# Earlier x prefetch for chunk 3 in the idle output buffer, with the start-up work of rounds 0 and 1 reordered

A Trainium2 kernel in raw Bass, reviewed for correctness before it was run.

## The reference

~~~python
import numpy as np
import jax
import jax.numpy as jnp
def _softmax(x, axis=-1):
    return jax.nn.softmax(x, axis=axis)
def _gelu(x):
    return jax.nn.gelu(x, approximate=True)
def _silu(x):
    return jax.nn.silu(x)
def _sigmoid(x):
    return jax.nn.sigmoid(x)
def _layernorm(x, axis=-1, eps=1e-05):
    m = jnp.mean(x, axis=axis, keepdims=True)
    v = jnp.var(x, axis=axis, keepdims=True)
    return (x - m) / jnp.sqrt(v + eps)
def _scatter_add(tgt, idx, src, axis=0):
    return tgt.at[idx].add(src)
def _segment_sum(src, seg, n):
    return jax.ops.segment_sum(src, seg, n)
kernel_name = 'mk_seq_postln_d1_jaxref_r4_e7b352'
def setup_inputs(seed: int=0):
    np.random.seed(seed)
    _w = jnp.asarray
    def _L0_attn_setup():
        import jax, jax.numpy as jnp
        import numpy as np
        import math
        B, T, C = (64, 128, 256)
        LAYER_ID, N_LAYER = (6, 12)
        def _wkv(w, u, k, v):
            b, t, c = k.shape
            def step(carry, kv):
                aa, bb, pp = carry
                kt, vt = kv
                ww = u + kt
                q = jnp.maximum(pp, ww)
                e1 = jnp.exp(pp - q)
                e2 = jnp.exp(ww - q)
                y = (e1 * aa + e2 * vt) / (e1 * bb + e2)
                ww2 = pp + w
                q2 = jnp.maximum(ww2, kt)
                e1 = jnp.exp(ww2 - q2)
                e2 = jnp.exp(kt - q2)
                return ((e1 * aa + e2 * vt, e1 * bb + e2, q2), y)
            init = (jnp.zeros((b, c), k.dtype), jnp.zeros((b, c), k.dtype), jnp.full((b, c), -1e+38, k.dtype))
            _, ys = jax.lax.scan(step, init, (jnp.swapaxes(k, 0, 1), jnp.swapaxes(v, 0, 1)))
            return jnp.swapaxes(ys, 0, 1)
        key = jax.random.key(seed)
        k1, k2, k3, k4, k5 = jax.random.split(key, 5)
        r01 = LAYER_ID / N_LAYER
        r10 = 1.0 - r01
        i = jnp.arange(C, dtype=jnp.float32)
        ddd = i / C
        time_decay = -5.0 + 8.0 * (i / (C - 1)) ** (0.7 + 1.3 * r01)
        zigzag = ((jnp.arange(C) + 1) % 3 - 1).astype(jnp.float32) * 0.5
        time_first = jnp.full((C,), math.log(0.3), jnp.float32) + zigzag
        time_mix_k = (ddd ** r10).reshape(1, 1, C)
        time_mix_v = (ddd ** r10 + 0.3 * r01).reshape(1, 1, C)
        time_mix_r = (ddd ** (0.5 * r10)).reshape(1, 1, C)
        x = jax.random.normal(k1, (B, T, C), jnp.float32)
        Wk = jax.random.normal(k2, (C, C), jnp.float32) * 0.02
        Wv = jax.random.normal(k3, (C, C), jnp.float32) * 0.02
        Wr = jax.random.normal(k4, (C, C), jnp.float32) * 0.02
        Wo = jax.random.normal(k5, (C, C), jnp.float32) * 0.02
        return {'x': x, 'time_decay': time_decay, 'time_first': time_first, 'time_mix_k': time_mix_k, 'time_mix_v': time_mix_v, 'time_mix_r': time_mix_r, 'Wk': Wk, 'Wv': Wv, 'Wr': Wr, 'Wo': Wo}
    _L0_attn_in = _L0_attn_setup()
    def _L0_ffn_setup():
        import jax, jax.numpy as jnp
        import numpy as np
        DIM = 256
        HIDDEN = 768
        SCALE = 1.0 / 127.0
        def _dequant(w_int, dtype):
            return w_int.astype(dtype) * jnp.asarray(SCALE, dtype)
        key = jax.random.key(seed)
        k_x, k_g, k_u, k_d = jax.random.split(key, 4)
        x = jax.random.normal(k_x, (4, 512, DIM), dtype=jnp.float32)
        w_gate = jax.random.randint(k_g, (HIDDEN, DIM), -127, 128, dtype=jnp.int32)
        w_up = jax.random.randint(k_u, (HIDDEN, DIM), -127, 128, dtype=jnp.int32)
        w_down = jax.random.randint(k_d, (DIM, HIDDEN), -127, 128, dtype=jnp.int32)
        return {'x': x, 'w_gate': w_gate, 'w_up': w_up, 'w_down': w_down}
    _L0_ffn_in = _L0_ffn_setup()
    _d = {'L0_attn_x': _L0_attn_in['x'], 'L0_attn_time_decay': _L0_attn_in['time_decay'], 'L0_attn_time_first': _L0_attn_in['time_first'], 'L0_attn_time_mix_k': _L0_attn_in['time_mix_k'], 'L0_attn_time_mix_v': _L0_attn_in['time_mix_v'], 'L0_attn_time_mix_r': _L0_attn_in['time_mix_r'], 'L0_attn_Wk': _L0_attn_in['Wk'], 'L0_attn_Wv': _L0_attn_in['Wv'], 'L0_attn_Wr': _L0_attn_in['Wr'], 'L0_attn_Wo': _L0_attn_in['Wo'], 'L0_ffn_w_gate': _L0_ffn_in['w_gate'], 'L0_ffn_w_up': _L0_ffn_in['w_up'], 'L0_ffn_w_down': _L0_ffn_in['w_down']}
    _x0 = _d['L0_attn_x']
    _d['L0_attn_x'] = jax.random.normal(jax.random.fold_in(jax.random.key(seed), 1), (1, 4096, 256), dtype=_x0.dtype)
    del _x0
    return _d
def reference(L0_attn_x, L0_attn_time_decay, L0_attn_time_first, L0_attn_time_mix_k, L0_attn_time_mix_v, L0_attn_time_mix_r, L0_attn_Wk, L0_attn_Wv, L0_attn_Wr, L0_attn_Wo, L0_ffn_w_gate, L0_ffn_w_up, L0_ffn_w_down):
    def _L0_attn_ref(x, time_decay, time_first, time_mix_k, time_mix_v, time_mix_r, Wk, Wv, Wr, Wo):
        import jax, jax.numpy as jnp
        import numpy as np
        import math
        B, T, C = (64, 128, 256)
        LAYER_ID, N_LAYER = (6, 12)
        def _wkv(w, u, k, v):
            b, t, c = k.shape
            def step(carry, kv):
                aa, bb, pp = carry
                kt, vt = kv
                ww = u + kt
                q = jnp.maximum(pp, ww)
                e1 = jnp.exp(pp - q)
                e2 = jnp.exp(ww - q)
                y = (e1 * aa + e2 * vt) / (e1 * bb + e2)
                ww2 = pp + w
                q2 = jnp.maximum(ww2, kt)
                e1 = jnp.exp(ww2 - q2)
                e2 = jnp.exp(kt - q2)
                return ((e1 * aa + e2 * vt, e1 * bb + e2, q2), y)
            init = (jnp.zeros((b, c), k.dtype), jnp.zeros((b, c), k.dtype), jnp.full((b, c), -1e+38, k.dtype))
            _, ys = jax.lax.scan(step, init, (jnp.swapaxes(k, 0, 1), jnp.swapaxes(v, 0, 1)))
            return jnp.swapaxes(ys, 0, 1)
        xx = jnp.pad(x, ((0, 0), (1, 0), (0, 0)))[:, :-1]
        xk = x * time_mix_k + xx * (1.0 - time_mix_k)
        xv = x * time_mix_v + xx * (1.0 - time_mix_v)
        xr = x * time_mix_r + xx * (1.0 - time_mix_r)
        k = jnp.einsum('btc,dc->btd', xk, Wk)
        v = jnp.einsum('btc,dc->btd', xv, Wv)
        sr = jax.nn.sigmoid(jnp.einsum('btc,dc->btd', xr, Wr))
        w = -jnp.exp(time_decay)
        rwkv = sr * _wkv(w, time_first, k, v)
        return jnp.einsum('btc,dc->btd', rwkv, Wo)
    def _L0_ffn_ref(x, w_gate, w_up, w_down):
        import jax, jax.numpy as jnp
        import numpy as np
        DIM = 256
        HIDDEN = 768
        SCALE = 1.0 / 127.0
        def _dequant(w_int, dtype):
            return w_int.astype(dtype) * jnp.asarray(SCALE, dtype)
        wg = _dequant(w_gate, x.dtype)
        wu = _dequant(w_up, x.dtype)
        wd = _dequant(w_down, x.dtype)
        gate = jnp.einsum('bsd,hd->bsh', x, wg)
        up = jnp.einsum('bsd,hd->bsh', x, wu)
        h = jax.nn.silu(gate) * up
        return jnp.einsum('bsh,dh->bsd', h, wd)
    x = L0_attn_x
    x = _layernorm(x + _L0_attn_ref(x, L0_attn_time_decay, L0_attn_time_first, L0_attn_time_mix_k, L0_attn_time_mix_v, L0_attn_time_mix_r, L0_attn_Wk, L0_attn_Wv, L0_attn_Wr, L0_attn_Wo), axis=-1)
    x = _layernorm(x + _L0_ffn_ref(x, L0_ffn_w_gate, L0_ffn_w_up, L0_ffn_w_down), axis=-1)
    return x
_drawn_inputs = setup_inputs
def setup_inputs(seed=0):
    import zlib
    import numpy as np
    out = dict(_drawn_inputs(seed))
    spreads = {}
    factors = {'L0_attn_time_first': 8.0,
     'L0_attn_time_mix_k': 8.0,
     'L0_attn_time_mix_v': 5.546,
     'L0_attn_time_mix_r': 8.0,
     'L0_attn_Wk': 8.0,
     'L0_attn_Wr': 8.0}
    for name, (base, spread) in spreads.items():
        noise = np.random.default_rng([zlib.crc32(name.encode()), seed]).standard_normal(out[name].shape)
        drawn = base * np.exp(spread * noise) if base else spread * noise
        out[name] = jnp.asarray(drawn.astype(out[name].dtype))
    for name, factor in factors.items():
        out[name] = (out[name] * factor).astype(out[name].dtype)
    return out
~~~

## The kernel before

This version passed the check below.

Parts that the change does not touch are left out, as marked.

~~~python
import concourse.bass as bass
from concourse import mybir
from contextlib import ExitStack
def rwkv_swiglu_kernel(nc: bass.Bass, xT: bass.AP, x: bass.AP, params: bass.AP, wk: bass.AP, wv: bass.AP,
                       wr: bass.AP, wo: bass.AP, wg: bass.AP, wu: bass.AP, wd: bass.AP, out: bass.AP):
    f32 = mybir.dt.float32
    f32r = mybir.dt.float32r
    i32 = mybir.dt.int32
    ALU = mybir.AluOpType
    ACT = mybir.ActivationFunctionType
    P = 128
    T, C = x.shape
    H = wd.shape[0]
    N = 512
    NC = T // N + 1
    CH = C // P
    NT = N // P
    NM = H // P
    NP = NM - 2
    NH = 3
    SCALE = 1.0 / 127.0
    EPS = 1e-5
    EXACT = 4096.0
    START = -1e38
    DECAY, FIRST, MIX = 0, 1, 2
    K, V, R = range(3)
    IN_NEW, IN_OLD, OUT = range(3)
    NW = 3
    CAP = 30.0
# ... lines 30 to 33 left out
    with ctx:
        def sb(name, shape, dt=f32):
            return ctx.enter_context(nc.sbuf_tensor(name, shape, dt))
        def ps(name, shape):
            return ctx.enter_context(nc.psum_tensor(name, shape, f32))
        def sem(name):
            return ctx.enter_context(nc.semaphore(name))
# ... lines 41 to 77 left out
        rwkv = sb("rwkv", [P, CH, N])
        res1 = sb("res1", [P, NT, C])
        stats1 = sb("stats1", [P, NT, 6])
        mv1 = sb("mv1", [P, NT, 2])
        lnv1 = sb("lnv1", [P, NT])
        rstd1 = sb("rstd1", [P, NT])
        shift1 = sb("shift1", [P, NT])
        x1 = sb("x1", [P, NT, C])
        x1_last = xt0[:, :, 0:C]
        res2_last = mix[:, 1, K, :, 0:C]
        y_last = mix[:, 1, V, :, 0:C]
        x1hi = sb("x1hi", [P, CH, N], f32r)
        x1lo = sb("x1lo", [P, CH, N], f32r)
        act = sb("act", [P, 2, N])
        hid = sb("hid", [P, NH, N])
        dx0 = act[:, 0, :].rearrange("p (h n) -> p h n", h=CH)
        mix0 = hid[:, :, :].rearrange("p i (h n) -> p i h n", h=CH)
        hhi = sb("hhi", [P, NM, N], f32r)
        hlo = sb("hlo", [P, NM, N], f32r)
        res2 = sb("res2", [P, NT, C])
        stats2 = sb("stats2", [P, NT, 6])
        mv2 = sb("mv2", [P, NT, 2])
        lnv2 = sb("lnv2", [P, NT])
        rstd2 = sb("rstd2", [P, NT])
        shift2 = sb("shift2", [P, NT])
        y = sb("y", [P, NT, C])
        bank_a = ps("bank_a", [P, 2, N])
        bank_b = ps("bank_b", [P, 2, N])
        bank_c = ps("bank_c", [P, 2, N])
        bank_d = ps("bank_d", [P, 2, N])
        attn = bank_b[:, :, :].rearrange("p b (n c) -> p (b n) c", c=C)
        ffn = bank_a[:, :, :].rearrange("p b (n c) -> p (b n) c", c=C)
        par_in = sem("par_in")
        wk_in = sem("wk_in")
        wv_in = sem("wv_in")
        wr_in = sem("wr_in")
        wo_in = sem("wo_in")
        wg_in = sem("wg_in")
# ... lines 116 to 125 left out
        ident_zero = sem("ident_zero")
        ident_ready = sem("ident_ready")
        state_zero = sem("state_zero")
        wg_ready = sem("wg_ready")
        wu_ready = sem("wu_ready")
        wd_ready = sem("wd_ready")
        ffn_w_f32_ready = sem("ffn_w_f32_ready")
        squares_ready = sem("squares_ready")
        squares_max_ready = sem("squares_max_ready")
        out_of_range_ready = sem("out_of_range_ready")
# ... lines 136 to 190 left out
        shift2_ready = sem("shift2_ready")
        y_ready = sem("y_ready")
        y_last_ready = sem("y_last_ready")
        block = ctx.enter_context(nc.Block())
        def first(c):
            return isinstance(c, int) and c == 0
        def last(c):
            return isinstance(c, int) and c == NC - 1
        def steps(c):
            return N // 2 if isinstance(c, int) and c in (0, NC - 1) else N
        def start(c):
            return 0 if first(c) else c * N - N // 2
        def x1_of(c):
            return x1_last if last(c) else x1
        def gate_bank(c):
            return bank_c if last(c) else bank_a
        def up_bank(c):
            return bank_d if last(c) else bank_b
        def halved(c):
            return N // steps(c)
        def place(c, i):
            return (1, 0, 2)[i] if isinstance(c, int) and c == 2 else i
        @block.sync
        def _(sp):
            def rows(c):
                return bass.ds(0 if first(c) else c * NT - NT // 2, steps(c) // P)
            def load_xt(c):
                if isinstance(c, int) and c == 2:
                    sp.wait_ge(last_steps_done, 1)
                elif not (isinstance(c, int) and c == 1):
                    sp.wait_ge(mixed, (c - 2) * (3 * CH))
                sp.dma_start(xt[:, :, 0:steps(c) + 1],
                             xT_v[:, :, bass.ds(start(c), steps(c) + 1)]).then_inc(xt_in, 16)
            def load_xrow(c):
                if not first(c):
                    sp.wait_ge(res1_ready, c * 2)
                sp.dma_start(xrow[:, 0:steps(c) // P, :],
                             x_v[:, rows(c), :]).then_inc(xrow_in, 16)
            def store(c):
                sp.wait_ge(y_ready, c * NT + NT)
                sp.dma_start(out_v[:, rows(c), :], y[:, 0:steps(c) // P, :]).then_inc(stored, 16)
            def store_half(c, b):
                sp.wait_ge(y_ready, c * NT + 2 * b + 2)
                sp.dma_start(out_v[:, bass.ds(c * NT - NT // 2 + 2 * b, 2), :],
                             y[:, 2 * b:2 * b + 2, :]).then_inc(stored, 16)
            def store_last():
                c = NC - 1
                sp.wait_ge(y_last_ready, steps(c) // P)
                sp.dma_start(out_v[:, rows(c), :], y_last[:, :, :]).then_inc(stored, 16)
            sp.dma_start(xt0[:, :, :], xT_v[:, :, 0:steps(0) + 1]).then_inc(xt0_in, 16)
            sp.dma_start(wkT[:, :, :], wk.rearrange("(h p) d -> p h d", p=P)).then_inc(wk_in, 16)
            load_xt(1)
            sp.dma_start(wg_i[:, :, :], wg.rearrange("(h p) n -> p h n", p=P)).then_inc(wg_in, 16)
            sp.dma_start(wu_i[:, :, :], wu.rearrange("(h p) n -> p h n", p=P)).then_inc(wu_in, 16)
            sp.dma_start(wd_i[:, :, :], wd.rearrange("(m p) c -> p m c", p=P)).then_inc(wd_in, 16)
            sp.dma_start(woT[:, :, :], wo.rearrange("(h p) d -> p h d", p=P)).then_inc(wo_in, 16)
            load_xrow(0)
            load_xt(2)
            load_xrow(1)
            load_xt(3)
            load_xrow(2)
            load_xt(4)
            def store_and_loads(j):
                store(j - 2)
                load_xrow(j + 1)
                load_xt(j + 3)
            store_and_loads(2)
            with sp.Fori(3, NC - 4) as j:
                store_and_loads(j)
            store_and_loads(NC - 4)
            store(NC - 5)
            load_xrow(NC - 2)
            store(NC - 4)
            load_xrow(NC - 1)
            store(NC - 3)
            store_half(NC - 2, 0)
            store_half(NC - 2, 1)
            store_last()
            sp.wait_ge(stored, 16 * (NC + 1))
        @block.gpsimd
        def _(pool):
            def diff(c, h):
                if h == 0:
                    pool.wait_ge(xt_in, c * 16)
                n = steps(c)
                nc.gpsimd.tensor_tensor(dx[:, h, 0:n], xt[:, h, 1:n + 1], xt[:, h, 0:n],
                                        ALU.subtract).then_inc(dx_ready, 1)
            def mixing(c, s, i, h):
                pool.wait_ge(dx_scaled, (c - 1) * (3 * CH) + (place(c, i) * CH + h + 1))
                n = steps(c)
                nc.gpsimd.tensor_tensor(mix[:, s, i, h, 0:n], mix[:, s, i, h, 0:n], xt[:, h, 0:n],
                                        ALU.add).then_inc(mixed, 1)
            def den_sum(c, h):
                pool.wait_ge(bb_ready, c * CH + (h + 1))
                pool.wait_ge(wts_ready, c * (NW * CH) + (NW * h + NW))
                pool.wait_ge(rwkv_ready, c)
                n = steps(c)
                nc.gpsimd.tensor_tensor(den[:, h, 0:n], wts[:, OUT, h, 0:n], state[:, 1, h, 0:n],
                                        ALU.add).then_inc(den_ready, 1)
            def out_arg(c, h):
                pool.wait_ge(gap_ready, c * CH + (h + 1))
                n = steps(c)
                nc.gpsimd.tensor_scalar(wts[:, OUT, h, 0:n], gap[:, h, 0:n], par[:, FIRST, h:h + 1], CAP, ALU.add,
                                        ALU.min).then_inc(out_arg_ready, 1)
            def carry_max(c):
                pool.wait_ge(gap_ready, (c - 1) * CH + CH)
                n = steps(c - 1)
                nc.gpsimd.tensor_copy(pmax[:, :, 0:1], pmax[:, :, n:n + 1]).then_inc(pmax_carried, 1)
            def carry_state(c):
                pool.wait_ge(num_ready_dve, c)
                n = steps(c - 1)
                nc.gpsimd.tensor_copy(state[:, :, :, 0:1], state[:, :, :, n:n + 1]).then_inc(state_carried, 1)
            def low_part(c, m):
                pool.wait_ge(hhi_ready, c * NM + (m + 1))
                if not first(c):
                    pool.wait_ge(ffn_ready, c * 2)
                n = steps(c)
                nc.gpsimd.tensor_tensor(hlo[:, m, 0:n], hid[:, m % NH, 0:n], hhi[:, m, 0:n].bitcast(f32),
                                        ALU.subtract).then_inc(hlo_ready, 1)
            def mix_chunk(c, s, which=range(3)):
                for i in which:
                    for h in range(CH):
# ... lines 313 to 316 left out
            def round_(j, s, ffn, ahead):
# ... lines 318 to 320 left out
                if ffn:
                    for m in range(NP):
                        if m == 2 and j == 1:
                            mix_chunk(2, 0, [V])
                        low_part(j - 1, m)
                if j == 1:
                    mix_chunk(2, 0, [K, R])
                if not last(j):
                    carry_state(j + 1)
                if ahead:
                    pool.wait_ge(rwkv_ready, j + 1)
                    diffs(j + 2)
                    mix_chunk(j + 2, s)
                if not last(j):
                    out_arg(j + 1, 0)
                    out_arg(j + 1, 1)
                    if not last(j + 1):
                        carry_max(j + 2)
            nc.gpsimd.memset(ident[:, :], 0.0).then_inc(ident_zero, 1)
            pool.wait_ge(ident_zero, 1)
            nc.gpsimd.affine_select(out=ident[:, :], in_=ident[:, :], compare_op=ALU.not_equal, fill=1.0, base=0,
                                    pattern=[[-1, P]], channel_multiplier=1).then_inc(ident_ready, 1)
            for h in range(CH):
                pool.wait_ge(r0_scaled, h + 1)
                nc.gpsimd.tensor_tensor(mix0[:, R, h, :], mix0[:, R, h, :], xt0[:, h, 0:steps(0)],
                                        ALU.add).then_inc(r0_mixed, 1)
            pool.wait_ge(par_in, 16)
            out_arg(0, 0)
            diffs(1)
            out_arg(0, 1)
            carry_max(1)
            pool.wait_ge(rwkv_ready, 1)
            for w_out, w_int, w_in, w_ready in ((wg_r, wg_i, wg_in, wg_ready), (wu_r, wu_i, wu_in, wu_ready),
                                                (wd_r, wd_i, wd_in, wd_ready)):
                pool.wait_ge(w_in, 16)
                nc.gpsimd.tensor_copy(w_out[:, :, :], w_int[:, :, :]).then_inc(w_ready, 1)
            out_arg(1, 0)
            out_arg(1, 1)
# ... lines 359 to 361 left out
            diffs(2)
            pool.wait_ge(wide_ready, 1)
            any_wide = pool.value_load(wide[0:1, 0:1], min_val=0, max_val=1)
            with pool.If(any_wide == 1):
                pool.wait_ge(squares_ready, 6)
                pool.wait_ge(wg_ready, 1)
                pool.wait_ge(wu_ready, 1)
                for w_int, w_f32 in ((wg_i, wg_f), (wu_i, wu_f), (wd_i, wd_f)):
                    nc.gpsimd.tensor_copy(w_f32, w_int[:, :, :]).then_inc(ffn_w_f32_ready, 1)
            round_(1, 1, True, True)
            round_(2, 0, True, True)
# ... lines 373 to 379 left out
        def _(sc):
            def weight(c, i, h):
                if i == OUT:
                    sc.wait_ge(out_arg_ready, c * CH + (h + 1))
                else:
                    sc.wait_ge(args_ready, c * (2 * CH) + (h * 2 + i + 1))
                n = steps(c)
                nc.scalar.activation(wts[:, i, h, 0:n], wts[:, i, h, 0:n], ACT.Exp,
                                     scale=-1.0 if i == IN_OLD else 1.0).then_inc(wts_ready, 1)
            def scale_dx(c, s, i, h):
                sc.wait_ge(dx_ready, (c - 1) * CH + (h + 1))
                if not (isinstance(c, int) and c < 3):
                    sc.wait_ge([k_ready, v_ready, r_ready][i], (c - 1) * CH)
                n = steps(c)
                nc.scalar.activation(mix[:, s, i, h, 0:n], dx[:, h, 0:n], ACT.Copy,
                                     scale=par[:, MIX + i, h:h + 1]).then_inc(dx_scaled, 1)
            def scale_chunk(c, s, which=range(3)):
                for i in which:
                    for h in range(CH):
                        scale_dx(c, s, i, h)
            def norm1(c):
                if last(c):
                    return
                sc.wait_ge(shift1_ready, c + 1)
                sc.wait_ge(x1T_ready, c * CH)
                sc.wait_ge(res2_ready, c * 2)
                for q in range(steps(c) // P):
                    nc.scalar.activation(x1_of(c)[:, q, :], res1[:, q, :], ACT.Identity, bias=shift1[:, q:q + 1],
                                         scale=rstd1[:, q:q + 1]).then_inc(x1_ready, halved(c))
            def norm2(c, rows):
                if 0 in rows:
                    sc.wait_ge(shift2_ready, c + 1)
                    if not first(c):
                        sc.wait_ge(stored, c * 16)
                for q in rows:
                    nc.scalar.activation(y[:, q, :], res2[:, q, :], ACT.Identity, bias=shift2[:, q:q + 1],
                                         scale=rstd2[:, q:q + 1]).then_inc(y_ready, halved(c))
            def log_den(c):
                sc.wait_ge(den_ready, c * CH + CH)
                n = steps(c)
                nc.scalar.activation(den[:, :, 0:n], den[:, :, 0:n], ACT.Ln, scale=2.0).then_inc(ln_ready, 1)
            def reciprocal(c):
                sc.wait_ge(ln_ready, c + 1)
                n = steps(c)
                nc.scalar.activation(den[:, :, 0:n], den[:, :, 0:n], ACT.Exp, scale=-1.0).then_inc(rec_ready, 1)
            def receptance(c):
                sc.wait_ge(r_ready, c * CH + CH)
                if not first(c):
# ... lines 428 to 430 left out
            def rstd(c, mv, lnv, rs, mv_ready, lnv_ready, rstd_ready):
                sc.wait_ge(mv_ready, c * NT + NT)
                nt = steps(c) // P
                nc.scalar.activation(lnv[:, 0:nt], mv[:, 0:nt, 1], ACT.Ln, bias=eps[:, 0:1]).then_inc(lnv_ready, 1)
                sc.wait_ge(lnv_ready, c + 1)
                nc.scalar.activation(rs[:, 0:nt], lnv[:, 0:nt], ACT.Exp, scale=-0.5).then_inc(rstd_ready, 1)
            def x1_high(c, h):
# ... lines 438 to 440 left out
                n = steps(c)
                nc.scalar.activation(x1hi[:, h, 0:n], bank_b[:, h, 0:n], ACT.Copy).then_inc(x1hi_ready, 1)
            def silu(c, m):
                sc.wait_ge(gate_ready, c * NM + (m + 1))
# ... lines 445 to 448 left out
                                     scale=SCALE).then_inc(act_ready, 1)
            def hid_high(c, m):
                sc.wait_ge(hid_ready, c * NM + (m + 1))
                if not first(c):
                    sc.wait_ge(ffn_ready, c * 2)
                n = steps(c)
                nc.scalar.activation(hhi[:, m, 0:n], hid[:, m % NH, 0:n], ACT.Copy).then_inc(hhi_ready, 1)
            def round_(j, s, ahead, nxt):
                sc.preload_act_table_set("silu_and_others")
                row_at = {1: 0, 2: 1, 3: 2, 4: 3} if not (isinstance(j, int) and j < 2) else {}
                for m in range(NM):
                    silu(j - 1, m)
                    if m == 0:
                        receptance(j)
                    if m in (1, 2) and isinstance(j, int) and j == 1:
                        scale_dx(2, 0, V, m - 1)
                    if m == 3:
                        hid_high(j - 1, m - 1)
                    if m in row_at and row_at[m] < steps(j - 2) // P:
                        norm2(j - 2, [row_at[m]])
                    if m not in (0, 3) and not (last(j) and m == NM - 1):
                        hid_high(j - 1, m - 1)
                sc.preload_act_table_set("natural_log_exp_and_others")
                log_den(j)
                if not last(j):
                    hid_high(j - 1, NM - 1)
                reciprocal(j)
                if last(j):
                    hid_high(j - 1, NM - 2)
                    hid_high(j - 1, NM - 1)
                if isinstance(j, int) and j == 1:
                    scale_chunk(2, 0, [K, R])
                if ahead:
                    scale_chunk(j + 2, s)
                first_norm(j, nxt)
            def first_norm(j, nxt):
                rstd(j, mv1, lnv1, rstd1, mv1_ready, lnv1_ready, rstd1_ready)
                norm1(j)
                if not first(j) and not last(j):
                    rstd(j - 1, mv2, lnv2, rstd2, mv2_ready, lnv2_ready, rstd2_ready)
                if nxt:
                    weights(j + 1, 0, range(2))
                x1_high(j, 0)
                x1_high(j, 1)
# ... lines 493 to 495 left out
            def range_check(n, i):
                w_int, w_in, half = ((wg_i, wg_in, 1), (wu_i, wu_in, 1), (wd_i, wd_in, NM // 2))[n]
                sc.wait_ge(w_in, 16)
                if n + i > 0:
                    sc.wait_ge(squares_ready, 2 * n + i)
                w_half = w_int[:, i * half:(i + 1) * half, :].rearrange("p a b -> p (a b)")
                nc.scalar.activation(y[:, :, :].rearrange("p a b -> p (a b)")[:, 0:H], w_half, ACT.Square,
                                     scale=1.0 / EXACT,
                                     accum_out=squares[:, 2 * n + i:2 * n + i + 1]).then_inc(squares_ready, 1)
            def weights(c, h, which=range(NW)):
                for i in which:
# ... lines 507 to 552 left out
        def _(dve):
# ... lines 554 to 561 left out
            def gaps(c, h):
                dve.wait_ge(pmax_ready, c * CH + (h + 1))
                n = steps(c)
                nc.vector.tensor_tensor(gap[:, h, 0:n], bank_a[:, h, 0:n], pmax[:, h, 0:n],
                                        ALU.subtract).then_inc(gap_ready, 1)
            def exp_args(c, h):
                dve.wait_ge(gap_ready, c * CH + (h + 1))
                n = steps(c)
                for i in (IN_NEW, IN_OLD):
                    nc.vector.tensor_scalar(wts[:, i, h, 0:n], gap[:, h, 0:n], decay[:, h:h + 1], 0.0, ALU.add,
                                            ALU.max if i == IN_OLD else ALU.min).then_inc(args_ready, 1)
            def weights_there(c, h):
                dve.wait_ge(wts_ready, c * (NW * CH) + (NW * h + 2))
# ... lines 575 to 617 left out
            def divide(c):
# ... lines 619 to 623 left out
                nc.vector.tensor_tensor(rwkv[:, :, 0:n], num[:, :, 0:n], den[:, :, 0:n],
                                        ALU.mult).then_inc(rwkv_ready, 1)
            def row_stats(c, res, stats, res_ready, stats_ready, tiles=None):
                for q in tiles or range(steps(c) // P):
                    if q % 2 == 0:
# ... lines 629 to 633 left out
            def residual1_stats(c):
                dve.wait_ge(xrow_in, c * 16 + 16)
                if not first(c):
                    dve.wait_ge(x1_ready, c * NT)
                for b in range(2 // halved(c)):
                    dve.wait_ge(attn_ready, c * 2 + halved(c) * (b + 1))
# ... lines 640 to 676 left out
            def residual2(c, banks=range(2)):
                if not first(c) and not last(c):
                    dve.wait_ge(y_ready, c * NT)
                for b in banks:
                    dve.wait_ge(ffn_ready, c * 2 + halved(c) * (b + 1))
# ... lines 682 to 689 left out
            def round_(j, ffn, nxt):
# ... lines 691 to 708 left out
                if last(j):
# ... lines 710 to 713 left out
                    low_part(j - 1, NM - 1)
                else:
                    hidden(5)
                    gate_num(j)
# ... lines 718 to 721 left out
                    divide(j)
                if last(j):
                    norm_stats1(j)
                    norm_rows(j, x1_last, res1, mv1, rstd1, rstd1_ready, x1_ready, halved(j))
                    residual2(j - 1, [0])
                    x1_low(j, 0)
                    x1_low(j, 1)
                    residual2(j - 1, [1])
                    return
                if first(j):
                    running_max(1, 0)
                    running_max(1, 1)
                    norm_stats1(0)
                    gaps(1, 0)
                    shift_rows1(0)
                    gaps(1, 1)
                    exp_args(1, 0)
                    range_flag()
                    exp_args(1, 1)
                    wide_flag()
                    x1_low(0, 0)
                    x1_low(0, 1)
                    begin_recurrence(1)
                    return
                residual2(j - 1, range(2 // halved(j - 1)))
                row_stats(j - 1, res2, stats2, res2_ready, stats2_ready)
                dve.wait_ge(stats2_ready, (j - 1) * NT + NT)
                residual1_stats(j)
                dve.wait_ge(stats1_ready, j * NT + NT)
                mean_var(j, stats1, mv1, mv1_ready)
                mean_var(j - 1, stats2, mv2, mv2_ready)
                running_max(j + 1, 0)
# ... lines 754 to 759 left out
                exp_args(j + 1, 1)
                x1_low(j, 0)
                x1_low(j, 1)
            def range_flag():
                dve.wait_ge(squares_ready, 6)
                nc.vector.tensor_reduce(squares_max[:, :], squares[:, :], mybir.AxisListType.X,
                                        ALU.max).then_inc(squares_max_ready, 1)
                dve.wait_ge(squares_max_ready, 1)
                nc.vector.tensor_scalar(out_of_range[:, :], squares_max[:, :], 1.0, None,
                                        ALU.is_gt).then_inc(out_of_range_ready, 1)
            def wide_flag():
                dve.wait_ge(out_of_range_total, 1)
                nc.vector.tensor_scalar(wide[:, :], bank_a[0:1, 0, 0:1], 1.0, None, ALU.min).then_inc(wide_ready, 1)
            def begin_recurrence(c):
                scan_bb(c, 0)
                new_kv(c, 0)
            def norm_stats1(c):
                residual1_stats(c)
                dve.wait_ge(stats1_ready, c * NT + NT)
                mean_var(c, stats1, mv1, mv1_ready)
            nc.vector.memset(eps[:, :], EPS)
            nc.vector.memset(zeros[:, :], 0.0).then_inc(zeros_ready, 1)
            nc.vector.memset(ones[:, :], 1.0)
            nc.vector.memset(pmax[:, :, 0:1], START)
            nc.vector.memset(state[:, :, :, 0:1], 0.0).then_inc(consts_ready, 1)
# ... lines 785 to 798 left out
            dve.wait_ge(decay_exp, 1)
            nc.vector.tensor_scalar(neg_decay[:, :], decay[:, :], -1.0, None, ALU.mult).then_inc(decay_ready, 1)
            dve.wait_ge(consts_ready, 1)
            dve.wait_ge(decay_ready, 1)
# ... lines 803 to 813 left out
            for m in range(NM):
                product(NC - 1, m)
                if m in (1, 2, 3, 4):
                    row_stats(NC - 2, res2, stats2, res2_ready, stats2_ready, [m - 1])
            dve.wait_ge(stats2_ready, (NC - 1) * NT)
            mean_var(NC - 2, stats2, mv2, mv2_ready)
            low_part(NC - 1, NM - 2)
# ... lines 821 to 823 left out
            row_stats(NC - 1, res2_last, stats2, res2_ready, stats2_ready)
            dve.wait_ge(stats2_ready, NC * NT)
            mean_var(NC - 1, stats2, mv2, mv2_ready)
            norm_rows(NC - 1, y_last, res2_last, mv2, rstd2, rstd2_ready, y_last_ready, 1)
        @block.tensor
        def _(pe):
# ... lines 830 to 832 left out
            def project(c, s, i, halves=range(CH)):
# ... lines 834 to 838 left out
                else:
                    pe.wait_ge(mixed, (c - 2) * (3 * CH) + (place(c, i) + 1) * CH)
                n = steps(c)
                mixed_x = mix0 if first(c) else mix[:, s]
                if not first(c):
                    if i == K:
                        pe.wait_ge(gap_ready, c * CH)
                        if not (isinstance(c, int) and c < 2):
                            pe.wait_ge(res2_ready, (c - 1) * 2)
# ... lines 848 to 858 left out
            def project_last_step(i, halves=range(CH)):
                w, bank = ((wkT, bank_a), (wvT, bank_d), (wrT, bank_c))[i]
                pe.wait_ge(xt_in, 16)
                if i == K:
                    pe.wait_ge(gap_ready, CH)
                elif i == V:
                    pe.wait_ge(num_parts, 1)
# ... lines 866 to 871 left out
                if i == V and halves[-1] == CH - 1:
                    mm.then_inc(last_steps_done, 1)
            def project_change(i):
                w, bank, ready = ((wkT, bank_a, k_ready), (wvT, bank_d, v_ready), (wrT, bank_c, r_ready))[i]
                for d in range(CH):
# ... lines 877 to 891 left out
            def transpose_x1(c):
                pe.wait_ge(x1_ready, c * NT + NT)
                for h in range(CH):
                    for q in range(steps(c) // P):
# ... lines 896 to 898 left out
            def gate_up(c, tiles, full):
                if 0 in tiles:
                    if first(c):
                        pe.wait_ge(gap_ready, 2 * CH)
                    elif not last(c):
                        pe.wait_ge(gap_ready, c * CH + 2 * CH)
                for m in tiles:
                    for w, bank, ready in ((wg_f if full else wg_r, gate_bank(c), gate_ready),
                                           (wu_f if full else wu_r, up_bank(c), up_ready)):
                        if not (first(c) and m < 2):
                            pe.wait_ge(act_ready if ready is gate_ready else hid_ready, c * NM + (m - 1))
                        for part, part_ready in ((x1hi, x1hi_ready), (x1lo, x1lo_ready)):
                            for h in range(CH):
# ... lines 912 to 914 left out
                                if full:
                                    xp = xp.bitcast(f32)
                                mm = nc.tensor.matmul(bank[:, m % 2, 0:steps(c)], w[:, h, m * P:(m + 1) * P], xp,
                                                      start=(h == 0 and part is x1hi),
                                                      stop=(h == CH - 1 and part is x1lo))
                        mm.then_inc(ready, 1)
            def down(c, tiles, full):
                w = wd_f if full else wd_r
                if 0 in tiles:
                    if last(c):
                        pe.wait_ge(res2_ready, c * 2)
                    else:
                        pe.wait_ge(act_ready, c * NM + NM)
                for m in tiles:
                    pe.wait_ge(hhi_ready, c * NM + (m + 1))
                    if m < NP:
                        pe.wait_ge(hlo_ready, c * NP + (m + 1))
                    else:
                        pe.wait_ge(hlo_last_ready, c * (NM - NP) + (m - NP + 1))
                    for q in range(steps(c) // P):
                        for part in (hhi, hlo):
                            hp = part[:, m, q * P:(q + 1) * P]
                            mm = nc.tensor.matmul(ffn[:, q, :], hp.bitcast(f32) if full else hp, w[:, m, :],
                                                  start=(m == 0 and q % 2 == 0 and part is hhi),
                                                  stop=(m == NM - 1 and part is hlo), skip_group_check=True)
                        if m == NM - 1 and q % 2 == 1:
                            mm.then_inc(ffn_ready, halved(c))
            def ffn_products(j, full):
                if full:
                    pe.wait_ge(ffn_w_f32_ready, 3)
                gate_up(j - 1, range(2), full)
                gate_up(j - 1, range(2, NM), full)
                if last(j):
                    down(j - 1, range(NM // 2), full)
                    attention_out(j)
                    down(j - 1, range(NM // 2, NM), full)
                elif isinstance(j, int) and j == 1:
                    down(0, range(3), full)
                    project(2, 0, V)
                    down(0, range(3, NM), full)
                else:
                    down(j - 1, range(NM), full)
            def round_(j, s, ffn, nxt, full=False):
                if ffn:
                    ffn_products(j, full)
                if first(j):
                    project_last_step(K)
                    project_change(K)
                    project_last_step(R)
                    project_last_step(V, [0])
                    pe.wait_ge(wo_in, 16)
                if not last(j):
                    attention_out(j)
                if first(j):
                    project_last_step(V, [1])
                    project_change(V)
                if nxt and not first(j):
                    project(j + 1, s, K)
                    if not (isinstance(j, int) and j == 1):
                        project(j + 1, s, V)
                if last(j + 1):
                    project(j + 1, s, R)
                if isinstance(j, int) and j == 1:
                    project(j + 1, s, R, [0])
                if first(j):
                    pe.wait_ge(ident_ready, 1)
                if last(j):
                    pe.wait_ge(recv_ready, NC)
                    keep_warm(bank_c, 2)
                transpose_x1(j)
                if first(j):
                    project_change(R)
                    pe.wait_ge(gap_ready, 2 * CH)
                    pe.wait_ge(out_of_range_ready, 1)
                    nc.tensor.matmul(bank_a[0:1, 0, 0:1], ones[:, :], out_of_range[:, :],
                                     start=True, stop=True).then_inc(out_of_range_total, 1)
                    pe.wait_ge(wide_ready, 1)
                if nxt and not first(j) and not last(j + 1):
                    project(j + 1, s, R, [1] if isinstance(j, int) and j == 1 else range(CH))
            pe.wait_ge(zeros_ready, 1)
            keep_warm(bank_c, 4)
            pe.wait_ge(wk_in, 16)
            project(0, 0, K)
            pe.wait_ge(wv_in, 16)
            project(0, 0, V)
            pe.wait_ge(wr_in, 16)
            project(0, 0, R)
            round_(0, 1, False, True)
            any_wide = pe.value_load(wide[0:1, 0:1], min_val=0, max_val=1)
            pe.wait_ge(wg_ready, 1)
            pe.wait_ge(wu_ready, 1)
            pe.wait_ge(wd_ready, 1)
            def rounds(full):
                round_(1, 0, True, True, full)
                round_(2, 1, True, True, full)
                with pe.Fori(3, NC - 2, 2) as j:
                    round_(j, 0, True, True, full)
                    round_(j + 1, 1, True, True, full)
                round_(NC - 2, 0, True, True, full)
                round_(NC - 1, 1, True, False, full)
                ffn_products(NC, full)
            with pe.If(any_wide == 0):
                rounds(False)
            with pe.Else():
                rounds(True)
def kernel(**inputs):
    import numpy as np
# ... lines 1022 to 1038 left out
    args = [nc.dram_tensor(k, v.shape, mybir.dt.from_np(v.dtype), kind="ExternalInput").ap()
            for k, v in arrays.items()]
    out = nc.dram_tensor("out", x.shape, mybir.dt.float32, kind="ExternalOutput").ap()
# ... lines 1042 to 1045 left out
~~~

## The change

The y buffer is idle from the weight range checks until the first output chunk is normalised, so chunk 3's transposed x is loaded into it early. That frees xt for chunk 4 as soon as chunk 2 is mixed. The weight range flag is computed earlier, with its cross-partition sum moved to an unused PSUM bank. Chunk 0's transposes, chunk 1's receptance projection and chunk 2's key scaling are reordered so that the engines wait less during start-up.

~~~diff
--- before.py
+++ after.py
@@ -99,9 +99,11 @@
         mv2 = sb("mv2", [P, NT, 2])
         lnv2 = sb("lnv2", [P, NT])
         rstd2 = sb("rstd2", [P, NT])
         shift2 = sb("shift2", [P, NT])
-        y = sb("y", [P, NT, C])
+        y_buf = sb("y_buf", [P, CH * (N + 1)])
+        y = y_buf[:, 0:NT * C].rearrange("p (n c) -> p n c", c=C)
+        xt3 = y_buf[:, :].rearrange("p (h n) -> p h n", h=CH)
         bank_a = ps("bank_a", [P, 2, N])
         bank_b = ps("bank_b", [P, 2, N])
         bank_c = ps("bank_c", [P, 2, N])
         bank_d = ps("bank_d", [P, 2, N])
@@ -199,8 +201,10 @@
         def steps(c):
             return N // 2 if isinstance(c, int) and c in (0, NC - 1) else N
         def start(c):
             return 0 if first(c) else c * N - N // 2
+        def xt_of(c):
+            return xt3 if isinstance(c, int) and c == 3 else xt
         def x1_of(c):
             return x1_last if last(c) else x1
         def gate_bank(c):
             return bank_c if last(c) else bank_a
@@ -216,11 +220,15 @@
                 return bass.ds(0 if first(c) else c * NT - NT // 2, steps(c) // P)
             def load_xt(c):
                 if isinstance(c, int) and c == 2:
                     sp.wait_ge(last_steps_done, 1)
+                elif isinstance(c, int) and c == 3:
+                    sp.wait_ge(squares_ready, 6)
+                elif isinstance(c, int) and c == 4:
+                    sp.wait_ge(mixed, 3 * CH)
                 elif not (isinstance(c, int) and c == 1):
                     sp.wait_ge(mixed, (c - 2) * (3 * CH))
-                sp.dma_start(xt[:, :, 0:steps(c) + 1],
+                sp.dma_start(xt_of(c)[:, :, 0:steps(c) + 1],
                              xT_v[:, :, bass.ds(start(c), steps(c) + 1)]).then_inc(xt_in, 16)
             def load_xrow(c):
                 if not first(c):
                     sp.wait_ge(res1_ready, c * 2)
@@ -247,10 +255,10 @@
             load_xrow(0)
             load_xt(2)
             load_xrow(1)
             load_xt(3)
+            load_xt(4)
             load_xrow(2)
-            load_xt(4)
             def store_and_loads(j):
                 store(j - 2)
                 load_xrow(j + 1)
                 load_xt(j + 3)
@@ -272,14 +280,14 @@
             def diff(c, h):
                 if h == 0:
                     pool.wait_ge(xt_in, c * 16)
                 n = steps(c)
-                nc.gpsimd.tensor_tensor(dx[:, h, 0:n], xt[:, h, 1:n + 1], xt[:, h, 0:n],
+                nc.gpsimd.tensor_tensor(dx[:, h, 0:n], xt_of(c)[:, h, 1:n + 1], xt_of(c)[:, h, 0:n],
                                         ALU.subtract).then_inc(dx_ready, 1)
             def mixing(c, s, i, h):
                 pool.wait_ge(dx_scaled, (c - 1) * (3 * CH) + (place(c, i) * CH + h + 1))
                 n = steps(c)
-                nc.gpsimd.tensor_tensor(mix[:, s, i, h, 0:n], mix[:, s, i, h, 0:n], xt[:, h, 0:n],
+                nc.gpsimd.tensor_tensor(mix[:, s, i, h, 0:n], mix[:, s, i, h, 0:n], xt_of(c)[:, h, 0:n],
                                         ALU.add).then_inc(mixed, 1)
             def den_sum(c, h):
                 pool.wait_ge(bb_ready, c * CH + (h + 1))
                 pool.wait_ge(wts_ready, c * (NW * CH) + (NW * h + NW))
@@ -329,14 +337,16 @@
                     carry_state(j + 1)
                 if ahead:
                     pool.wait_ge(rwkv_ready, j + 1)
                     diffs(j + 2)
-                    mix_chunk(j + 2, s)
+                    mix_chunk(j + 2, s, [K, V] if j == 1 else range(3))
                 if not last(j):
                     out_arg(j + 1, 0)
                     out_arg(j + 1, 1)
                     if not last(j + 1):
                         carry_max(j + 2)
+                if j == 1:
+                    mix_chunk(3, s, [R])
             nc.gpsimd.memset(ident[:, :], 0.0).then_inc(ident_zero, 1)
             pool.wait_ge(ident_zero, 1)
             nc.gpsimd.affine_select(out=ident[:, :], in_=ident[:, :], compare_op=ALU.not_equal, fill=1.0, base=0,
                                     pattern=[[-1, P]], channel_multiplier=1).then_inc(ident_ready, 1)
@@ -408,8 +418,10 @@
                                          scale=rstd1[:, q:q + 1]).then_inc(x1_ready, halved(c))
             def norm2(c, rows):
                 if 0 in rows:
                     sc.wait_ge(shift2_ready, c + 1)
+                    if first(c):
+                        sc.wait_ge(mixed, 2 * (3 * CH))
                     if not first(c):
                         sc.wait_ge(stored, c * 16)
                 for q in rows:
                     nc.scalar.activation(y[:, q, :], res2[:, q, :], ACT.Identity, bias=shift2[:, q:q + 1],
@@ -457,18 +469,22 @@
                 sc.preload_act_table_set("silu_and_others")
                 row_at = {1: 0, 2: 1, 3: 2, 4: 3} if not (isinstance(j, int) and j < 2) else {}
                 for m in range(NM):
                     silu(j - 1, m)
-                    if m == 0:
+                    if m == 0 and not (isinstance(j, int) and j == 1):
                         receptance(j)
                     if m in (1, 2) and isinstance(j, int) and j == 1:
                         scale_dx(2, 0, V, m - 1)
+                    if m in (3, 4) and isinstance(j, int) and j == 1:
+                        scale_dx(2, 0, K, m - 3)
                     if m == 3:
                         hid_high(j - 1, m - 1)
                     if m in row_at and row_at[m] < steps(j - 2) // P:
                         norm2(j - 2, [row_at[m]])
                     if m not in (0, 3) and not (last(j) and m == NM - 1):
                         hid_high(j - 1, m - 1)
+                    if m == 1 and isinstance(j, int) and j == 1:
+                        receptance(j)
                 sc.preload_act_table_set("natural_log_exp_and_others")
                 log_den(j)
                 if not last(j):
                     hid_high(j - 1, NM - 1)
@@ -476,9 +492,9 @@
                 if last(j):
                     hid_high(j - 1, NM - 2)
                     hid_high(j - 1, NM - 1)
                 if isinstance(j, int) and j == 1:
-                    scale_chunk(2, 0, [K, R])
+                    scale_chunk(2, 0, [R])
                 if ahead:
                     scale_chunk(j + 2, s)
                 first_norm(j, nxt)
             def first_norm(j, nxt):
@@ -730,16 +746,16 @@
                     return
                 if first(j):
                     running_max(1, 0)
                     running_max(1, 1)
+                    range_flag()
                     norm_stats1(0)
                     gaps(1, 0)
                     shift_rows1(0)
+                    wide_flag()
                     gaps(1, 1)
                     exp_args(1, 0)
-                    range_flag()
                     exp_args(1, 1)
-                    wide_flag()
                     x1_low(0, 0)
                     x1_low(0, 1)
                     begin_recurrence(1)
                     return
@@ -768,9 +784,9 @@
                 nc.vector.tensor_scalar(out_of_range[:, :], squares_max[:, :], 1.0, None,
                                         ALU.is_gt).then_inc(out_of_range_ready, 1)
             def wide_flag():
                 dve.wait_ge(out_of_range_total, 1)
-                nc.vector.tensor_scalar(wide[:, :], bank_a[0:1, 0, 0:1], 1.0, None, ALU.min).then_inc(wide_ready, 1)
+                nc.vector.tensor_scalar(wide[:, :], bank_b[0:1, 1, 0:1], 1.0, None, ALU.min).then_inc(wide_ready, 1)
             def begin_recurrence(c):
                 scan_bb(c, 0)
                 new_kv(c, 0)
             def norm_stats1(c):
@@ -942,8 +958,10 @@
             def ffn_products(j, full):
                 if full:
                     pe.wait_ge(ffn_w_f32_ready, 3)
                 gate_up(j - 1, range(2), full)
+                if isinstance(j, int) and j == 1:
+                    project_change(R)
                 gate_up(j - 1, range(2, NM), full)
                 if last(j):
                     down(j - 1, range(NM // 2), full)
                     attention_out(j)
@@ -965,31 +983,28 @@
                     pe.wait_ge(wo_in, 16)
                 if not last(j):
                     attention_out(j)
                 if first(j):
+                    pe.wait_ge(out_of_range_ready, 1)
+                    nc.tensor.matmul(bank_b[0:1, 1, 0:1], ones[:, :], out_of_range[:, :],
+                                     start=True, stop=True).then_inc(out_of_range_total, 1)
                     project_last_step(V, [1])
                     project_change(V)
+                    pe.wait_ge(ident_ready, 1)
+                    pe.wait_ge(wide_ready, 1)
+                    return
                 if nxt and not first(j):
                     project(j + 1, s, K)
                     if not (isinstance(j, int) and j == 1):
                         project(j + 1, s, V)
                 if last(j + 1):
                     project(j + 1, s, R)
                 if isinstance(j, int) and j == 1:
                     project(j + 1, s, R, [0])
-                if first(j):
-                    pe.wait_ge(ident_ready, 1)
                 if last(j):
                     pe.wait_ge(recv_ready, NC)
                     keep_warm(bank_c, 2)
                 transpose_x1(j)
-                if first(j):
-                    project_change(R)
-                    pe.wait_ge(gap_ready, 2 * CH)
-                    pe.wait_ge(out_of_range_ready, 1)
-                    nc.tensor.matmul(bank_a[0:1, 0, 0:1], ones[:, :], out_of_range[:, :],
-                                     start=True, stop=True).then_inc(out_of_range_total, 1)
-                    pe.wait_ge(wide_ready, 1)
                 if nxt and not first(j) and not last(j + 1):
                     project(j + 1, s, R, [1] if isinstance(j, int) and j == 1 else range(CH))
             pe.wait_ge(zeros_ready, 1)
             keep_warm(bank_c, 4)
@@ -1000,12 +1015,13 @@
             pe.wait_ge(wr_in, 16)
             project(0, 0, R)
             round_(0, 1, False, True)
             any_wide = pe.value_load(wide[0:1, 0:1], min_val=0, max_val=1)
-            pe.wait_ge(wg_ready, 1)
-            pe.wait_ge(wu_ready, 1)
-            pe.wait_ge(wd_ready, 1)
             def rounds(full):
+                transpose_x1(0)
+                pe.wait_ge(wg_ready, 1)
+                pe.wait_ge(wu_ready, 1)
+                pe.wait_ge(wd_ready, 1)
                 round_(1, 0, True, True, full)
                 round_(2, 1, True, True, full)
                 with pe.Fori(3, NC - 2, 2) as j:
                     round_(j, 0, True, True, full)
~~~

## The check

The check is the build for the chip, then a run in the instruction-level simulator with its race detector on. The run must end, and the outputs must be finite and agree with the reference within bounds. The ways it can end:

A. it passes
B. a data race: two accesses to the same memory (SBUF, PSUM or DRAM) that nothing orders, a PSUM bank conflict among them
C. a semaphore race: a wait that different increments can meet, or an increment or clear that is not ordered with a wait and can change what the wait sees
D. deadlock or hang: instructions wait on each other for ever, whether the build finds the cycle, the simulator stops, or the run times out
E. NaN or inf turns up in an output or on the way
F. wrong values: finite, but they differ from the reference by more than the check allows
G. a read of memory that was never written or still holds another tile's data, or an access out of bounds
H. the build refuses the kernel: no space, an operand or instruction that the hardware rules do not allow, or a check of the builder such as low-precision accumulation
I. the chip stops the program with an error

## The review, before the run

Constants: NC = 9, CH = 2, NT = 4, NM = 6. Chunks 0 and 8 have 256 steps, the others 512.

**y_buf, shared by scratch, xt3 and y.** The range checks write it first. The DMA for chunk 3 follows `sp.wait_ge(squares_ready, 6)`. GpSimd reads xt3 in `diff(3)` and `mixing(3)`. `norm2(0)` overwrites it after `sc.wait_ge(mixed, 2 * (3 * CH))` = 12, which covers chunks 2 and 3. The views fit: 2·513 = 1026 floats, of which y takes 1024. The growth is 8 bytes per partition.

**xt.** `load_xt(4)` waits for mixed ≥ 6, so chunk 2's readers are finished. `load_xt(5)` waits for 18, which covers chunks 2 to 4. The bytes are safe.

**xt_in, the place that deserves the least trust.** All these loads add 16 to one semaphore, and `diff(c)` waits for `c * 16`. Before the change, each load started only after a consumer had seen the previous one land:
- `load_xt(2)` waited for last_steps_done, which lies behind the PE's `xt_in` ≥ 16.
- `load_xt(3)` waited for mixed 6, which lies behind `xt_in` ≥ 32.
- `load_xt(4)` waited for mixed 12, which lies behind `xt_in` ≥ 48.

Now `load_xt(3)` waits only for squares, and `load_xt(4)` waits for mixed 6. On GpSimd the sixth mixed increment comes from `mix_chunk(2, 0, [K, R])`. That precedes `diffs(3)`, the first wait for 48. So mixed 6 proves only that `xt_in` reached 32, and nothing orders completion of load 3 before the start of load 4.

Both DMAs may be in flight. The wait for 48 can then be met by 32 plus load 4's 16, or by a mixture of the two, while xt3 is still incomplete. Both go out on SP, but the Trainium skill's DMA page says that completion is not FIFO per issuing engine and asks for one semaphore per in-flight slot.

In practice load 3 is issued much earlier, so the values would probably be right. The ordering is still unproven, and a race detector should object. `stored` also has several DMAs outstanding at the end, but its last wait asks for the full 160, which is unambiguous.

**Range flag.** The sum goes to `bank_b[0:1, 1, 0:1]`. `attention_out(0)` fills only two 256-column tiles, which is bank 0 of bank_b. DVE reads the sum, then PE waits for wide_ready before `transpose_x1(0)` rewrites bank_b. Safe.

**Deadlock in round 0.** PE waits for out_of_range_ready after `attention_out(0)`. DVE issues `range_flag` before `norm_stats1(0)`, and `wide_flag` after it. This closes if ACT runs its six range checks before it needs mv1 of chunk 0. Those calls are in omitted lines, so a small doubt remains.

**project_change(R).** bank_c is untouched by `gate_up(0)`, which uses bank_a and bank_b. The first two gate tiles need no act_ready. `receptance(1)` waits for r_ready 4 after `silu(0, 1)`, and PE reaches that without needing it. `scale_dx(3, R)` still waits for r_ready 4 before overwriting the mix slot.

**dx_scaled order.** Chunk 2 runs V, K, R on ACT, matching `place`. Chunk 3 runs K, V, R on both engines. `diffs(3)` follows all of chunk 2's mixing, so dx is free.

**mix_chunk(3, s, [R]) after out_arg.** It depends on `gaps(2)`, which does not depend on `norm2(0)`. No cycle.

**transpose_x1(0) inside both branches.** ident_ready and wide_ready are waited for in round 0. bank_a is still guarded by `gap_ready` ≥ 4 in `gate_up`.

**SP order.** `load_xrow(2)` now sits behind mixed 6, which does not need xrow 2. No cycle.

**Numerics.** The formulas are unchanged.

Chances: A 0.27, B 0.06, C 0.55, D 0.06, E 0.01, F 0.02, G 0.01, H 0.02, I 0.00.

Forecast: C

## The result

The version failed with a semaphore race.

~~~text
SemaphoreRace: Pool (I-184) waits for semaphore $109 xt_in >= 32, which can be met by SP (I-61) (incremented it to 32) and also by SP (I-65) (incremented it to 48): on hardware the wait may pass after either.
~~~

## The repair

A later version passed the same check. Against the failing version:

~~~diff
--- before.py
+++ after.py
@@ -113,18 +113,19 @@
         wk_in = sem("wk_in")
         wv_in = sem("wv_in")
         wr_in = sem("wr_in")
         wo_in = sem("wo_in")
         wg_in = sem("wg_in")
         wu_in = sem("wu_in")
         wd_in = sem("wd_in")
         xt0_in = sem("xt0_in")
         xt_in = sem("xt_in")
+        xt3_in = sem("xt3_in")
         xrow_in = sem("xrow_in")
         stored = sem("stored")
         decay_exp = sem("decay_exp")
         decay_ready = sem("decay_ready")
         consts_ready = sem("consts_ready")
         zeros_ready = sem("zeros_ready")
         ident_zero = sem("ident_zero")
         ident_ready = sem("ident_ready")
         state_zero = sem("state_zero")
@@ -222,19 +223,20 @@
                 if isinstance(c, int) and c == 2:
                     sp.wait_ge(last_steps_done, 1)
                 elif isinstance(c, int) and c == 3:
                     sp.wait_ge(squares_ready, 6)
                 elif isinstance(c, int) and c == 4:
                     sp.wait_ge(mixed, 3 * CH)
                 elif not (isinstance(c, int) and c == 1):
                     sp.wait_ge(mixed, (c - 2) * (3 * CH))
                 sp.dma_start(xt_of(c)[:, :, 0:steps(c) + 1],
-                             xT_v[:, :, bass.ds(start(c), steps(c) + 1)]).then_inc(xt_in, 16)
+                             xT_v[:, :, bass.ds(start(c), steps(c) + 1)]).then_inc(xt3_in if isinstance(c, int) and c == 3
+                                                                                     else xt_in, 16)
             def load_xrow(c):
                 if not first(c):
                     sp.wait_ge(res1_ready, c * 2)
                 sp.dma_start(xrow[:, 0:steps(c) // P, :],
                              x_v[:, rows(c), :]).then_inc(xrow_in, 16)
             def store(c):
                 sp.wait_ge(y_ready, c * NT + NT)
                 sp.dma_start(out_v[:, rows(c), :], y[:, 0:steps(c) // P, :]).then_inc(stored, 16)
             def store_half(c, b):
@@ -273,19 +275,22 @@
             store(NC - 3)
             store_half(NC - 2, 0)
             store_half(NC - 2, 1)
             store_last()
             sp.wait_ge(stored, 16 * (NC + 1))
         @block.gpsimd
         def _(pool):
             def diff(c, h):
                 if h == 0:
-                    pool.wait_ge(xt_in, c * 16)
+                    if c == 3:
+                        pool.wait_ge(xt3_in, 16)
+                    else:
+                        pool.wait_ge(xt_in, (c if c < 3 else c - 1) * 16)
                 n = steps(c)
                 nc.gpsimd.tensor_tensor(dx[:, h, 0:n], xt_of(c)[:, h, 1:n + 1], xt_of(c)[:, h, 0:n],
                                         ALU.subtract).then_inc(dx_ready, 1)
             def mixing(c, s, i, h):
                 pool.wait_ge(dx_scaled, (c - 1) * (3 * CH) + (place(c, i) * CH + h + 1))
                 n = steps(c)
                 nc.gpsimd.tensor_tensor(mix[:, s, i, h, 0:n], mix[:, s, i, h, 0:n], xt_of(c)[:, h, 0:n],
                                         ALU.add).then_inc(mixed, 1)
             def den_sum(c, h):
~~~

## Which parts matter

Each of these was run through the same check:

- only the part of the repair at lines 122 to 122 (from `xrow_in = sem("xrow_in")`) of the failing version: failed with a semaphore race, as before
- the repair without its part at lines 231 to 231 (from `xT_v[:, :, bass.ds(start(c), steps(c) + 1)]).then_inc(xt_in, 16)`) of the failing version: failed with a semaphore race, as before
- the repair without its part at lines 282 to 282 (from `pool.wait_ge(xt_in, c * 16)`) of the failing version: deadlocked ("DeadlockException: Deadlock detected! / simulate(): machine quiescent with 33 timeline(s) still parked — deadlock: /   core 0 I-1611: parked on SemWait { wait: SyncWait { sync_type: semaphore, id: 163, ant_name: Some("rstd1_ready"), wait_mode: sem_ge_imm, wait_value: Some(3), wait_reg: None }, receive_overhead_ns: 7 }")

## Why

**The fault.** Every `load_xt` for chunks 1 and up adds 16 to one semaphore, `xt_in`, and `diff(c)` waits for `c * 16`. That count identifies a load only if the previous one has landed before the next one starts. The change removed that guarantee for chunk 3.

In SP order the loads are `load_xt(1)` (to 16), `load_xt(2)` (to 32) and `load_xt(3)` (to 48). These values match the message: I-61 is the load of chunk 2, I-65 the load of chunk 3, and the Pool wait for 32 is that of `diff(2, 0)`.

Before the change, `load_xt(3)` waited for `mixed` ≥ 6. GpSimd reaches that only after mixing chunk 2, which comes after `diff(2)` has waited for `xt_in` ≥ 32. So load 2 had landed before load 3 began.

The new branch waits with `sp.wait_ge(squares_ready, 6)`. The squares come from the weight range checks and say nothing about `xt_in` ≥ 32. `load_xrow(1)` stands between the two loads, but it waits for chunk 0's residual, which does not need load 2.

Both loads may therefore be in flight when GpSimd waits for 32. The count starts at 16, because `load_xt(2)` lies behind the PE's wait for 16. Sixteen more can come from load 2, from load 3, or from a mixture.

By the code, the wait for 48 has a similar weakness. `load_xt(4)` now waits for `mixed` ≥ 6, which does not prove that load 3 has landed. The message names only the wait for 32, and whether the tool would also object at 48 is not shown.

**The repair.** It gives load 3 its own semaphore, `xt3_in`. On `xt_in` the loads then count 1, 2, 4, 5 and so on, to 16, 32, 48, 64, and `(c if c < 3 else c - 1) * 16` matches them. Load 4 starts after `mixed` 6, so after the wait for 32. Load 5 starts after `mixed` 18, so after `diff(4)`'s wait for 48. No two `xt_in` loads overlap, and `xt3_in` has one producer. This cures the ordering and keeps the early prefetch.

The runs of parts agree:
- The declaration alone changes nothing.
- Without the change to `.then_inc`, load 3 still counts on `xt_in`, and the check fails with a semaphore race as before.
- Without the new waits, the run deadlocks. In GpSimd order, `diff(4)` waits for `xt_in` ≥ 64 and `mixing(4)` comes after it. In SP order, `load_xt(4)` brings `xt_in` only to 48, and `load_xt(5)`, which would bring 64, first waits for `mixed` ≥ 18. Increments 13 to 18 are `mixing(4)`, so each waits for the other.

The parked wait printed there is `rstd1_ready` ≥ 3, which is chunk 2's. That fits: in ACT's round 2, `scale_chunk(4)` comes before `first_norm(2)` and needs `dx_ready` from `diff(4)`. The other parked waits are not shown.

**Unrelated lines.** The moved flag sum in bank_b, the reordered projections, transposes and scalings, and the y_buf views all stand unchanged in the version that passed.

## On a chip

It can do harm: the Trainium skill's page on DMA bandwidth and descriptors says that completion is not FIFO per issuing engine, and reports stale partitions on trn2 when two DMAs in flight shared one semaphore. Here `diff(2)` could read parts of xt that still hold chunk 1's columns. How often this timing would occur is shown by nothing above.

## The review in hindsight

The forecast, C, was right, and so was the semaphore. The deciding step was to list what each load's old guard implied about `xt_in` and to see that the new guards imply less.

The flaw is the pair of loads. The review wrote that "`load_xt(3)` waited for mixed 6, which lies behind `xt_in` ≥ 32" and that it now "waits only for squares", but it did not draw the nearest consequence: load 2 may still be in flight beside load 3, so `diff(2)`'s wait for 32 is ambiguous. It worked only on loads 3 and 4 and on the wait for 48.

Its "mixed 6 proves only that `xt_in` reached 32" is true as written, but the review did not go on to ask which load had brought the count to 32. The remark "In practice load 3 is issued much earlier, so the values would probably be right" applies only to the pair it examined. Counting the start values of `load_xt(2)` and `load_xt(3)` against `pool.wait_ge(xt_in, c * 16)` would have shown the earlier case.

## What to carry to other kernels

When a DMA is issued earlier by giving it a new guard, ask what the old guard proved besides a free buffer: often it also proved that the previous DMA on the same semaphore had landed. For each wait on a shared DMA semaphore, list every DMA that can be in flight at that point, beginning with the one just before the moved load. A separate semaphore for the load that runs ahead removed the ambiguity here. With such a split, check that the load's reader waits on the new semaphore and that the later thresholds on the old one are renumbered: without the new waits this kernel deadlocked.
